# A change to a kernel

A Trainium2 kernel in raw Bass. Each change is traced through the code before it is run; then its result is given, and at the end why.

## The inputs

From the reference program:

~~~python
kernel_name = 'mk_gnn_preln_d1_gnn_r8_69c336'
_drawn_inputs = setup_inputs
def setup_inputs(seed: int=0):
    np.random.seed(seed)
    _w = jnp.asarray
    def _rec_inputs():
        import jax
        import jax.numpy as jnp
        _gk = jax.random.key(seed)
        x = -0.0003713 + 1 * jax.random.normal(jax.random.fold_in(_gk, 1), (12500, 128), jnp.float32)
        _s = jax.random.randint(jax.random.fold_in(_gk, 2), (100000,), 0, 12500, jnp.int32)
        _d = jax.random.randint(jax.random.fold_in(_gk, 3), (100000,), 0, 12500, jnp.int32)
        _loop = jnp.arange(12500, dtype=jnp.int32)
        src = jnp.concatenate([_s, _d, _loop])
        dst = jnp.concatenate([_d, _s, _loop])
        _o = jnp.argsort(dst, stable=True)
        src = src[_o]
        dst = dst[_o]
        return (x, src, dst)
    x, src, dst = _rec_inputs()
    def _L0_gnn_setup():
        import jax, jax.numpy as jnp
        import numpy as np
        N = 12500
        E = 100000
        IN = 128
        OUT = 128
        def layer_norm(x, g, b, eps=1e-05):
            m = x.mean(-1, keepdims=True)
            v = jnp.mean((x - m) ** 2, axis=-1, keepdims=True)
            return (x - m) * jax.lax.rsqrt(v + eps) * g + b
        key = jax.random.key(seed)
        ks = jax.random.split(key, 8)
        s = 1.0 / np.sqrt(IN)
        x = jax.random.normal(ks[0], (N, IN), jnp.float32)
        edge_index = jax.random.randint(ks[1], (2, E), 0, N)
        batch = jnp.zeros((N,), jnp.int32)
        W1a = jax.random.normal(ks[2], (IN, IN), jnp.float32) * s
        W1b = jax.random.normal(ks[3], (IN, IN), jnp.float32) * s
        ln1_g = jnp.ones((IN,), jnp.float32)
        ln1_b = jnp.zeros((IN,), jnp.float32)
        ln2_g = jnp.ones((IN,), jnp.float32)
        ln2_b = jnp.zeros((IN,), jnp.float32)
        w = jnp.ones((IN,), jnp.float32)
        W2a = jax.random.normal(ks[4], (IN, 2 * IN), jnp.float32) * (1.0 / np.sqrt(2 * IN))
        W2b = jax.random.normal(ks[5], (OUT, IN), jnp.float32) * s
        return {'x': x, 'edge_index': edge_index, 'batch': batch, 'W1a': W1a, 'W1b': W1b, 'ln1_g': ln1_g, 'ln1_b': ln1_b, 'w': w, 'ln2_g': ln2_g, 'ln2_b': ln2_b, 'W2a': W2a, 'W2b': W2b}
    _L0_gnn_all = _L0_gnn_setup()
    _L0_gnn_in = {k: v for k, v in _L0_gnn_all.items() if k in ('W1a', 'W1b', 'ln1_g', 'ln1_b', 'w', 'ln2_g', 'ln2_b', 'W2a', 'W2b')}
    del _L0_gnn_all
    return {'x': x, 'src': src, 'dst': dst, 'L0_gnn_W1a': _L0_gnn_in['W1a'], 'L0_gnn_W1b': _L0_gnn_in['W1b'], 'L0_gnn_ln1_g': _L0_gnn_in['ln1_g'], 'L0_gnn_ln1_b': _L0_gnn_in['ln1_b'], 'L0_gnn_w': _L0_gnn_in['w'], 'L0_gnn_ln2_g': _L0_gnn_in['ln2_g'], 'L0_gnn_ln2_b': _L0_gnn_in['ln2_b'], 'L0_gnn_W2a': _L0_gnn_in['W2a'], 'L0_gnn_W2b': _L0_gnn_in['W2b']}
def setup_inputs(seed=0):
    import zlib
    import numpy as np
    out = dict(_drawn_inputs(seed))
    spreads = {'L0_gnn_ln1_g': (1.0, 0.2),
     'L0_gnn_ln1_b': (0.0, 0.1),
     'L0_gnn_w': (1.0, 0.2),
     'L0_gnn_ln2_g': (1.0, 0.2),
     'L0_gnn_ln2_b': (0.0, 0.1)}
    factors = {}
    for name, (base, spread) in spreads.items():
        noise = np.random.default_rng([zlib.crc32(name.encode()), seed]).standard_normal(out[name].shape)
        drawn = base * np.exp(spread * noise) if base else spread * noise
        out[name] = jnp.asarray(drawn.astype(out[name].dtype))
    for name, factor in factors.items():
        out[name] = (out[name] * factor).astype(out[name].dtype)
    return out
~~~

## The kernel

This version passes the check below. Parts that the changes do not touch are left out, as marked.

~~~python
import math
from contextlib import ExitStack
import concourse.bass as bass
from concourse import mybir
F32 = mybir.dt.float32
BF16 = mybir.dt.bfloat16
F16 = mybir.dt.float16
I32 = mybir.dt.int32
ALU = mybir.AluOpType
ACT = mybir.ActivationFunctionType
AX = mybir.AxisListType
ds = bass.ds
P = 128
EPS = 1e-5
BATCH = 7
DN = 14
DWIN = 12
DCOL = 128
STRIDE = 136
CH = 6
NCH = 6
NPRE = 6
RAWS = 71
WIN = 64
PER = DN + CH * NCH
TICKS = CH * NCH
HALF = TICKS // 2
WIDTH = 704
ROW = 386
def gnn_kernel(nc, x, src, dst, W1a, W1b, ln1_g, ln1_b, w, ln2_g, ln2_b, W2a, W2b, out):
    N, D = x.shape
    E, = src.shape
    NT = -(-N // P)
    NPAD = NT * P
    LAST = N - (NT - 1) * P
    ET = -(-E // P)
    EB = -(-ET // P)
    NB = NT // BATCH
    FULL = E // P
    TAIL = E - FULL * P
    PRE = NPRE * CH
    NP = (ET - PRE) // PER
    REST = ET - PRE - NP * PER
    NM = NPRE + NP * NCH
    NS = NM + -(-REST // CH)
# ... lines 46 to 56 stand in the diff
        if s < NM:
            return PRE + (s - NPRE) // NCH * PER + DN + (s - NPRE) % NCH * CH
        return PRE + NP * PER + (s - NM) * CH
# ... lines 60 to 63 left out
    def begins(r):
        return PRE + TICKS * r
    def raw_of(s, k):
        g, last = divmod(s - NPRE, NCH // 2)
# ... lines 68 to 104 left out
    after = {}
    for t in range(done[NP - 1], NT):
        after[t] = T_LAST + 5
# ... lines 108 to 114 left out
    before = [None] * NT
    for t in range(NT):
        turn[t] = lane[:t + 1].count(lane[t])
        before[t] = max((i for i in range(t) if lane[i] == lane[t]), default=None)
# ... lines 119 to 122 left out
    def sums_after(t):
        r = next((r for r in range(NP) if done[r + 1] > t), NP)
        if r < NP:
            return added["dense", r], r % 2, origin[r]
# ... lines 127 to 147 stand in the diff
        end = (b + 1) * BATCH * ROW // 2 - (NT * ROW // 2 - NT * D)
        return min(NB - 3, (end - 1) // (BATCH * D)) + 1 if end > 0 else 0
    def combine_tick(r):
        return begins(r + 1)
    table = nc.dram_tensor("messages", [NPAD, D], F32, kind="Internal").ap()
    with ExitStack() as ctx:
        def sb(name, shape, dt=F32):
            return ctx.enter_context(nc.sbuf_tensor(name, shape, dt))
        def sem(name):
            return ctx.enter_context(nc.semaphore(name))
        def part(whole, at, *shape):
            size = 1
            for n in shape:
                size *= n
            a = whole[:, at:at + size]
            names = "abc"[:len(shape)]
            return a.rearrange(f"p ({' '.join(names)}) -> p {' '.join(names)}", **dict(zip(names, shape)))
        TAB = NT * ROW // 2
        XOFF = TAB - NT * D
        mem = sb("mem", [P, TAB + NRAW * D])
        parts = mem[:, 0:TAB].bitcast(BF16).rearrange("p (t c) -> p t c", c=ROW)
        x_flat = mem[:, XOFF:TAB]
        x_all = part(mem, XOFF, NT, D)
# ... lines 171 to 187 stand in the diff
        xn, hn, hT, z1, aT, z2, fT, hid, res = (lane_buffers(i) for i in range(9))
        src_raw = part(gh, 0, EB, P).bitcast(I32)
        src_f = part(gh, EB * P, EB, P)
        dst_raw = part(nodes, 0, EB, P).bitcast(I32)
        dst_f = part(nodes, EB * P, EB, P)
        w_nat = part(nodes, 2 * EB * P, 5, P)
# ... lines 194 to 206 stand in the diff
        key = sb("key", [P, EB * P])
        key_low = idx[:, :].bitcast(F32)
        idx_dense = idx[:, PRE:PRE + NP * PER].rearrange("p (r k) -> p r k", k=PER)[:, :, 0:DN]
        low_dense = key_low[:, PRE:PRE + NP * PER].rearrange("p (r k) -> p r k", k=PER)[:, :, 0:DN]
        off_i = sb("off_i", [1, ND], I32)
        base_i = sb("base_i", [1, NP + NS], I32)
# ... lines 213 to 219 stand in the diff
        ones = sb("ones", [P, P])
        iota_r = sb("iota_r", [P, NT * DWIN], F16)
        iota_l = sb("iota_l", [P, P], BF16)
# ... lines 223 to 250 left out
        ps = ctx.enter_context(nc.psum_tensor("ps", [P, 8, 512], F32))
        flat = ps[:, :, :].rearrange("p b c -> p (b c)")
        psT = [flat[:, 0:BATCH * P], flat[:, 1024:1024 + BATCH * P]]
        psR = [flat[:, 2048:2048 + BATCH * P], flat[:, 3072:3072 + BATCH * P]]
# ... lines 255 to 261 stand in the diff
        pEh, pEr, pD, pDc = (ps[:, 7, i * P:(i + 1) * P] for i in range(4))
        pDD = ps[:, 7, 2 * P:4 * P].rearrange("p (k n) -> p k n", k=2)
        src_pad, dst_pad, x_pad = sem("src_pad"), sem("dst_pad"), sem("x_pad")
        src_in, dst_in = sem("src_in"), sem("dst_in")
        w_in, vec_in = sem("w_in"), sem("vec_in")
        ident_zero, consts, iota_set, iota_cast = sem("ident_zero"), sem("consts"), sem("iota_set"), sem("iota_cast")
        src_cast, dst_cast = sem("src_cast"), sem("dst_cast")
# ... lines 269 to 275 stand in the diff
        acc_zero = sem("acc_zero")
        x_in = [sem("x_in0"), sem("x_in1")]
        m_stats, m_joined, m_var, m_std, m_rstd, m_norm = (sem(n) for n in ("m_stats", "m_joined", "m_var", "m_std", "m_rstd", "m_norm"))
        m_h, m_hT, m_hTs, m_r, m_relu = (sem(n) for n in ("m_h", "m_hT", "m_hTs", "m_r", "m_relu"))
        r_out = [sem("r_out0"), sem("r_out1")]
        c_high, c_rest, c_mid, c_low = (sem(n) for n in ("c_high", "c_rest", "c_mid", "c_low"))
        r_set, built, taken, applied = sem("r_set"), sem("built"), sem("taken"), sem("applied")
        d_summed, spot_set, d_turned = sem("d_summed"), sem("spot_set"), sem("d_turned")
        got = [[sem(f"got{q}_{k}") for k in range(CH)] for q in range(4)]
        gathers_begun = sem("gathers_begun")
        hot_made, hot_ready, chunk_used = sem("hot_made"), sem("hot_ready"), sem("chunk_used")
        sums_set = sem("sums_set")
        xn_in = [sem(f"xn_in{i}") for i in range(4)]
        first_in, x_src_in = sem("first_in"), sem("x_src_in")
        e_var, e_std, e_rstd, e_norm, e_hs, e_turned, e_copied, e_made, e_msg = (
            sem(n) for n in ("e_var", "e_std", "e_rstd", "e_norm", "e_hs", "e_turned", "e_copied", "e_made", "e_msg"))
        u_h, u_hT, u_hTs = sem("u_h"), sem("u_hT"), sem("u_hTs")
        u_sums = sem("u_sums")
        u_raw, u_small, u_var, u_std, u_scale, u_z1, u_z1T, u_aT, u_y = (
            sem(n) for n in ("u_raw", "u_small", "u_var", "u_std", "u_scale", "u_z1", "u_z1T", "u_aT", "u_y"))
        u_var2, u_std2, u_scale2, u_z2, u_z2T, u_fT, u_hid, u_hids, u_o, u_res = (
            sem(n) for n in ("u_var2", "u_std2", "u_scale2", "u_z2", "u_z2T", "u_fT", "u_hid", "u_hids", "u_o", "u_res"))
        res_out = [sem(f"res_out{i}") for i in range(4)]
        g_idx, g_row, g_got, g_turned, g_copied, g_sum = (
            sem(n) for n in ("g_idx", "g_row", "g_got", "g_turned", "g_copied", "g_sum"))
# ... lines 301 to 303 left out
        block = ctx.enter_context(nc.Block())
        @block.sync
        def _(sp):
# ... lines 307 to 353 left out
            sp.wait_ge(x_in[1], 16 * (NB // 2 - 1))
            sp.wait_ge(x_pad, 1)
            sp.dma_start(x_all[:, NT - BATCH:NT - 1, :], x[(NT - BATCH) * P:(NT - 1) * P, :]
                         .rearrange("(t p) d -> p t d", p=P)).then_inc(x_in[1], 16)
            sp.dma_start(x_all[0:LAST, NT - 1, :], x[(NT - 1) * P:N, :]).then_inc(x_in[1], 16)
# ... lines 359 to 363 left out
            def load_tile(t, q, last=False):
                rows = LAST if last else P
                sp.dma_start(xn[q][0:rows, :], x[ds(t * P, rows), :]).then_inc(xn_in[q], 16)
            def store_tile(t, q, last=False):
                rows = LAST if last else P
                sp.wait_ge(u_res, t + 1)
                sp.dma_start(out[ds(t * P, rows), :], res[q][0:rows, :]).then_inc(res_out[q], 16)
            sp.wait_ge(flag_set, 1)
            flag = sp.value_load(flag_i[0:1, 0:1], min_val=0, max_val=1)
            with sp.If(flag == 0):
                load_tile(0, 0)
                load_tile(1, 1)
# ... lines 376 to 382 stand in the diff
                    store_tile(t, lane[t], last=t == NT - 1)
                    for i in range(t + 1, NT):
                        if before[i] == t:
                            load_tile(i, lane[i], last=i == NT - 1)
                for q in range(4):
                    sp.wait_ge(res_out[q], 16 * lane.count(q))
            with sp.Else():
                sp.dma_start(drow[:, :], dst[0:P].rearrange("(o e) -> o e", o=1)).then_inc(g_row, 16)
                with sp.Fori(1, FULL) as j:
                    sp.wait_ge(g_sum, j)
                    sp.dma_start(drow[:, :], dst[ds(j * P, P)].rearrange("(o e) -> o e", o=1)).then_inc(g_row, 16)
                sp.wait_ge(g_sum, FULL)
                sp.dma_start(drow[:, 0:TAIL], dst[FULL * P:E].rearrange("(o e) -> o e", o=1)).then_inc(g_row, 16)
# ... lines 396 to 407 left out
                for q in range(2):
                    sp.wait_ge(res_out[q], 16 * (NT // 2))
        @block.gpsimd
        def _(pool):
# ... lines 412 to 422 left out
            for g in range(NRAW):
                if g == NR0:
                    pool.wait_ge(idx_set, 1)
                index = idx_first[:, g % 2, g // 2:g // 2 + 1] if g < NR0 else idx[:, raw_tile(g):raw_tile(g) + 1]
# ... lines 427 to 434 stand in the diff
                    in_offset=bass.IndirectOffsetOnAxis(ap=index, axis=0))
            def gather_chunk(s):
                for k in range(chunk_tiles(s)):
                    if raw_of(s, k) is None:
                        at = chunk_first(s) + k
                        gather(s, k, idx[:, at:at + 1]).then_inc(got[s % 4][k], 16)
            for q in range(2):
                pool.wait_ge(r_out[q], 16 * (NB // 2))
# ... lines 443 to 464 left out
        def _(pe):
            pe.wait_ge(consts, 3)
            pe.wait_ge(src_cast, 1)
            def turn_edges(f, turned):
                for b in range(EB):
                    last = nc.tensor.transpose(flat[:, b * P:(b + 1) * P], f[:, b, :], ident[:, :])
# ... lines 471 to 473 left out
            for k in range(len(weights)):
                last = nc.tensor.transpose(flat[:, 2048 + k * P:2048 + (k + 1) * P], w_nat[:, k, :], ident[:, :])
# ... lines 476 to 478 left out
            def turn_h(i, q):
# ... lines 480 to 483 left out
                for k in range(BATCH):
                    last = nc.tensor.transpose(psT[q][:, k * P:(k + 1) * P], hb[:, q, k, :], ident[:, :])
                last.then_inc(m_hT, 1)
            def multiply_h(i, q):
# ... lines 488 to 491 left out
                for k in range(BATCH):
                    last = nc.tensor.matmul(psR[q][:, k * P:(k + 1) * P], hTb[:, q, k * P:(k + 1) * P], W1aT,
                                            start=True, stop=True)
                last.then_inc(m_r, 1)
# ... lines 496 to 502 left out
            pe.wait_ge(m_relu, NB)
# ... lines 504 to 506 left out
            by_period = key[0:1, PRE:PRE + NP * PER].rearrange("p (r k) -> p r k", k=PER)
            nc.tensor.matmul(ps[:, 6, 0:ND], ones[0:1, :], by_period[:, :, 0:DN], start=True, stop=True)
            nc.tensor.matmul(ps[:, 5, 0:NP * NCH], ones[0:1, :], by_period[:, :, DN:PER:CH], start=True, stop=True)
            nc.tensor.matmul(ps[:, 4, 0:NPRE], ones[0:1, :], key[0:1, 0:PRE:CH], start=True, stop=True)
# ... lines 511 to 517 stand in the diff
                pe.wait_ge(u_h, t + 1)
                if earlier is not None:
                    pe.wait_ge(u_res, earlier + 1)
                nc.tensor.transpose(pT[q], hn[q], ident[:, :]).then_inc(u_hT, 1)
# ... lines 522 to 542 left out
            def turn_raw(g):
                pe.wait_ge(e_hs, g + 1)
                if g >= 2:
                    pe.wait_ge(sums_set, added["dense", g // 2 - 1])
# ... lines 547 to 550 left out
            def begin_chunk(s):
                pe.wait_ge(hot_ready, s + 1)
                if s >= 2:
                    pe.wait_ge(sums_set, added["chunk", s - 2])
                nc.tensor.matmul(psC[s % 2], ones[:, :], hot_sum[:, s % 4, :], start=True, stop=True)
            def add_tile(s, k):
# ... lines 557 to 561 left out
                last = nc.tensor.matmul(psS[s % 2], gat[:, s % 4, k * D:(k + 1) * D], hot[:, s % 4, k, :],
                                        start=k == 0, stop=k == n - 1)
                if k == n - 1:
# ... lines 565 to 589 stand in the diff
                pe.wait_ge(spot_set, r + 1)
                pe.wait_ge(e_msg, min(2 * r + 2, NRAW))
                nc.tensor.matmul(pD, d_sum[:, 0:D], spot[:, :], start=True, stop=True)
                nc.tensor.matmul(pDc, d_sum[:, D:2 * D], spot[:, :], start=True, stop=True).then_inc(d_turned, 1)
            flag = pe.value_load(flag_i[0:1, 0:1], min_val=0, max_val=1)
            with pe.If(flag == 0):
                for p in range(TICKS_ALL):
# ... lines 597 to 601 left out
                    for t, o in nodes_at(p):
                        q = lane[t]
                        if o == 0:
                            if q > 1:
                                pe.wait_ge(taken, NBUILD)
                            turn_node_h(t, q, before[t])
                        if o == 1:
                            count, side, first = sums_after(t)
                            pe.wait_ge(sums_set, count)
                            at = t * P - first
# ... lines 612 to 621 left out
                            project(t, q)
                    g, o = divmod(p - PRE, HALF)
                    if 0 <= g < NRAW and o == 6:
# ... lines 625 to 632 stand in the diff
                    for r in range(NP):
                        if p == combine_tick(r) + 2:
                            place(r)
            with pe.Else():
                def turn_tile(j, first):
# ... lines 638 to 640 left out
                    nc.tensor.transpose(ps[:, 0, 0:P], gat[:, 0, 0:P], ident[:, :]).then_inc(g_turned, 1)
# ... lines 642 to 656 left out
        def _(act):
# ... lines 658 to 662 left out
            def normalise(i, q):
# ... lines 664 to 667 left out
                for k in range(BATCH):
                    t = b * BATCH + k
                    last = nc.scalar.activation(hb[:, q, k, :], x_flat[:, ds(t * D, D)], ACT.Relu,
                                                scale=rs_all[:, ds(t, 1)], bias=nm_all[:, ds(t, 1)])
# ... lines 672 to 706 left out
            def high_part(b):
                if covered(b):
                    act.wait_ge(c_low, covered(b))
                nc.scalar.copy(part_of(b, 0), messages(b)).then_inc(c_high, 1)
            def mid_part(b):
                act.wait_ge(c_rest, b + 1)
                nc.scalar.copy(part_of(b, 1), messages(b)).then_inc(c_mid, 1)
            def columns_of(batch):
                return nc.values_load_multi_w_load_instructions(
                    off_i[0:1, batch * DN:(batch + 1) * DN], engines=[mybir.EngineType.Activation],
                    min_val=0, max_val=STRIDE - DWIN, skip_runtime_bounds_check_because="the flag says that they are in range")[1]
# ... lines 718 to 731 stand in the diff
            def node_h(t, q, n):
                act.wait_ge(xn_in[q], 16 * n)
                nc.scalar.activation(hn[q], xn[q], ACT.Relu, scale=rs_all[:, ds(t, 1)],
                                     bias=nm_all[:, ds(t, 1)]).then_inc(u_h, 1)
            def keep_node_h(t, q, n):
                act.wait_ge(u_hT, t + 1)
                nc.scalar.copy(hT[q], pT[q]).then_inc(u_hTs, 1)
# ... lines 739 to 758 left out
            def raw_h(g):
                act.wait_ge(e_norm, g + 1)
                nc.scalar.activation(e_h[:, :], x_src[:, g, :], ACT.Relu,
                                     scale=e_sc[:, 1:2], bias=e_sc[:, 2:3]).then_inc(e_hs, 1)
            def raw_keep(g):
                act.wait_ge(e_turned, g + 1)
                nc.scalar.copy(e_hT[:, :], pEh).then_inc(e_copied, 1)
            def raw_relu(g):
                s = NPRE + g * (NCH // 2) + NCH // 2 - 1
                act.wait_ge(e_made, g + 1)
# ... lines 769 to 774 stand in the diff
            with act.If(flag == 0):
                for q in range(2):
                    act.wait_ge(r_out[q], 16 * (NB // 2))
                high_part(0)
                for p in range(TICKS_ALL):
# ... lines 780 to 786 stand in the diff
                        if o == 0:
                            keep_node_h(*at)
                        if o == 2:
                            std_sum(*at)
# ... lines 791 to 807 left out
                    if p in convert_at:
                        b = convert_at[p]
                        behind = b + 1 < NB and covered(b + 1) <= b
# ... lines 811 to 821 stand in the diff
                        act.wait_ge(c_low, NB)
            with act.Else():
                act.wait_ge(g_sum, ET)
# ... lines 825 to 829 left out
                        one_node(2 * i + q, q, i + 1)
        @block.vector
        def _(dve):
# ... lines 833 to 838 stand in the diff
            nc.vector.tensor_copy(src_f[:, :, :], src_raw[:, :, :]).then_inc(src_cast, 1)
            dve.wait_ge(src_turned, 1)
            nc.vector.tensor_copy(idx[:, :], flat[:, 0:EB * P]).then_inc(idx_set, 1)
# ... lines 842 to 847 left out
            nc.vector.tensor_copy(iota_r[:, :], iota_f[:, :]).then_inc(iota_cast, 1)
            def base_at(s):
                return ND + (s - NPRE if NPRE <= s < NM else NP * NCH + (s if s < NPRE else NPRE + s - NM))
            def find_keys():
                dve.wait_ge(dst_turned, 1)
                nc.vector.tensor_copy(key[:, :], flat[:, 0:EB * P]).then_inc(dst_set, 1)
                dve.wait_ge(idx_set, 1)
                nc.vector.tensor_scalar(parted, idx_dense, 7, None, ALU.arith_shift_right).then_inc(prep, 1)
# ... lines 856 to 858 left out
                nc.vector.tensor_copy(base_b[:, ND + NP * NCH:ND + NS], ps[:, 4, 0:NPRE + NS - NM]).then_inc(prep, 1)
                dve.wait_ge(prep, 2)
                by_period = key[:, PRE:PRE + NP * PER].rearrange("p (r k) -> p r k", k=PER)
                dense_b = base_b[:, 0:ND].rearrange("p (r j) -> p r j", j=DN)
                chunk_b = base_b[:, ND:ND + NP * NCH].rearrange("p (r c) -> p r c", c=NCH)
                nc.vector.tensor_tensor(off_b, dense_b, dense_b[:, :, 0:1].broadcast_to([P, NP, DN]),
                                        ALU.subtract).then_inc(prep, 1)
                dve.wait_ge(dst_set, 1)
                nc.vector.tensor_tensor(by_period[:, :, 0:DN], by_period[:, :, 0:DN], dense_b, ALU.subtract)
                for c in range(NCH):
                    a = DN + c * CH
                    nc.vector.tensor_tensor(by_period[:, :, a:a + CH], by_period[:, :, a:a + CH],
                                            chunk_b[:, :, c:c + 1].broadcast_to([P, NP, CH]), ALU.subtract)
# ... lines 872 to 879 stand in the diff
                                      base_b[0:1, ND + NP * NCH:ND + NP * NCH + NPRE])
                nc.vector.tensor_scalar(rel[:, ND + NP * NCH + NPRE:ND + NS], base_b[0:1, ND + NP * NCH + NPRE:ND + NS],
                                        shift_o[:, NP:NP + 1], None, ALU.subtract)
                nc.vector.memset(bad[:, :], 0.0).then_inc(prep, 1)
# ... lines 884 to 922 stand in the diff
            def find_places():
                nc.vector.tensor_scalar(past, off_b, iota_p[:, 0:1], None, ALU.is_le).then_inc(pos_made, 1)
                dve.wait_ge(pos_made, 1)
                nc.vector.tensor_scalar(off_b[:, :, 0], off_b[:, :, DN - 1], float(DWIN), iota_p[:, 0:1],
                                        ALU.add, ALU.is_le).then_inc(pos_made, 1)
                nc.vector.tensor_reduce(pos[:, :], past, AX.X, ALU.add).then_inc(pos_made, 1)
                dve.wait_ge(pos_made, 3)
                nc.vector.scalar_tensor_tensor(out=pos[:, :], in0=off_b[:, :, 0], scalar=float(2 * P), in1=pos[:, :],
                                               op0=ALU.mult, op1=ALU.subtract).then_inc(pos_made, 1)
                dve.wait_ge(pos_made, 4)
                nc.vector.tensor_scalar(pos[:, :], pos[:, :], iota_p[:, 0:1], 1.0, ALU.add, ALU.add).then_inc(pos_made, 1)
# ... lines 934 to 937 left out
            def set_diagonals():
                dve.wait_ge(vec_in, 16 * len(vectors))
                dve.wait_ge(consts, 3)
                nc.vector.tensor_scalar(vec2[:, 0:1], vec[:, 2:3], 1.0, None, ALU.add).then_inc(vec_set, 1)
# ... lines 942 to 945 left out
            def spreads(i, q, extra=0):
                b = 2 * i + q
                dve.wait_ge(x_in[q], 16 * (i + 1) + extra)
                for k in range(BATCH):
                    last = nc.vector.bn_stats(st1[:, q, k, :], x_flat[:, ds((b * BATCH + k) * D, D)])
# ... lines 951 to 1004 left out
            def rest_of(b):
                dve.wait_ge(c_high, b + 1)
                nc.vector.tensor_tensor(messages(b), messages(b), part_of(b, 0), ALU.subtract).then_inc(c_rest, 1)
            def low_part(b):
                dve.wait_ge(c_mid, b + 1)
                nc.vector.tensor_tensor(part_of(b, 2), messages(b), part_of(b, 1), ALU.subtract)
                nc.vector.memset(parts[:, b * BATCH:(b + 1) * BATCH, 3 * D:3 * D + 1], 1.0).then_inc(c_low, 1)
# ... lines 1012 to 1024 stand in the diff
                if s >= 4:
                    dve.wait_ge(chunk_used, s - 3)
                nc.vector.tensor_tensor(hot[:, s % 4, 0:n, :], win.unsqueeze(1).broadcast_to([P, n, WIN]),
                                        key[:, a:a + n].unsqueeze(2).broadcast_to([P, n, WIN]),
                                        ALU.is_equal).then_inc(hot_made, 1)
            def ready_counts(s):
                dve.wait_ge(hot_made, s + 1)
                nc.vector.tensor_reduce(hot_sum[:, s % 4, :], hot[:, s % 4, 0:chunk_tiles(s), :].rearrange("p k w -> p w k"),
                                        AX.X, ALU.add).then_inc(hot_ready, 1)
            def add_chunk(s):
                side, count, at = chunk_period(s) % 2, added["chunk", s], NP + base_at(s) - ND
                at = dve.value_load(base_i[0:1, at:at + 1], min_val=0, max_val=WIDTH - WIN)
                dve.wait_ge(chunk_used, s + 1)
                dve.wait_ge(sums_set, count - 1)
# ... lines 1039 to 1045 stand in the diff
                if r == 0:
                    dve.wait_ge(pos_made, 5)
                nc.vector.tensor_scalar(spot[:, :], iota_n[:, :], pos[:, r:r + 1], None,
                                        ALU.is_equal).then_inc(spot_set, 1)
            def add_dense(r):
                side, count = r % 2, added["dense", r]
                at = dve.value_load(base_i[0:1, r:r + 1], min_val=0, max_val=WIDTH - P)
                dve.wait_ge(d_turned, r + 1)
                dve.wait_ge(sums_set, count - 1)
                nc.vector.tensor_tensor(both[:, side, :, ds(at, P)], both[:, side, :, ds(at, P)], pDD,
                                        ALU.add).then_inc(sums_set, 1)
            def shift(r):
# ... lines 1058 to 1060 left out
                dve.wait_ge(sums_set, count)
                nc.vector.tensor_copy(both[:, 1 - side, :, 0:WIDTH - gone], both[:, side, :, gone:WIDTH]).then_inc(sums_set, 1)
                nc.vector.memset(both[:, 1 - side, :, WIDTH - gone:WIDTH], 0.0).then_inc(sums_set, 1)
# ... lines 1064 to 1086 left out
            def agg_norm(t, q, n):
# ... lines 1088 to 1090 left out
                nc.vector.tensor_scalar(z1[q], pSum[q], mv2[:, q, 0:1], small[:, q, 4:5],
                                        ALU.subtract, ALU.mult).then_inc(u_z1, 1)
# ... lines 1093 to 1097 left out
            def mix_norm(t, q, n):
# ... lines 1099 to 1102 left out
                nc.vector.tensor_scalar(z2[q], pY[q], mv3[:, q, 0:1], small[:, q, 6:7],
                                        ALU.subtract, ALU.mult).then_inc(u_z2, 1)
            def residual(t, q, n):
# ... lines 1106 to 1109 left out
                nc.vector.tensor_tensor(res[q], pOut[q], xn[q], ALU.add).then_inc(u_res, 1)
            dve.wait_ge(flag_set, 1)
            flag = dve.value_load(flag_i[0:1, 0:1], min_val=0, max_val=1)
            for q in range(2):
                dve.wait_ge(r_out[q], 16 * (NB // 2))
            dve.wait_ge(w_turned, 1)
            with dve.If(flag == 0):
# ... lines 1117 to 1125 stand in the diff
                        if p % CH == 0 and 0 < p // CH < NS:
                            add_chunk(p // CH - 1)
                        if p == END:
# ... lines 1129 to 1137 left out
                        for t, o in nodes_at(p):
                            at = t, lane[t], turn[t]
# ... lines 1140 to 1154 left out
                        if p % CH == 1 and p // CH + 2 < NS:
                            ready_hot(p // CH + 2)
                        if p % CH == 2 and p // CH + 2 < NS:
# ... lines 1158 to 1166 stand in the diff
                        if b and covered(b) < b:
                            low_part(b - 1)
                        if b + 1 == NB or covered(b + 1) > b:
                            low_part(b)
            with dve.Else():
# ... lines 1172 to 1175 left out
                def add_edges(j, n):
                    dve.wait_ge(g_row, 16 * (j + 1))
                    dve.wait_ge(g_turned, j + 1)
                    nc.vector.tensor_copy(gT[:, :], ps[:, 0, 0:P]).then_inc(g_copied, 1)
                    dve.drain()
                    with dve.Fori(0, n) as e:
                        at = dve.value_load(drow[0:1, ds(e, 1)], min_val=0, max_val=N - 1)
# ... lines 1183 to 1186 left out
                with dve.Fori(0, FULL) as j:
                    nc.vector.tensor_copy(idx_now[:, 0:1], idx[:, ds(j, 1)]).then_inc(g_idx, 1)
# ... lines 1189 to 1216 left out
~~~

## The check

Each version is built for the chip and then run in the instruction-level simulator with its race detector on. The run must end, and the outputs must be finite and agree with the reference within bounds. A version can fail by a data race, a semaphore race, a deadlock, NaN or inf, wrong values, a read of memory that it has not written, or a refusal by the build. The simulator fills memory that was never written with NaN and refuses most reads of bytes that still belong to an earlier tile.

## Change 1, to the kernel above

~~~diff
--- before.py
+++ after.py
@@ -46,11 +46,11 @@
     ND = NP * DN
     NRAW = min(RAWS, 2 * NP)
     NR0 = 10
-    HI = (NT + NT // 2 % 2 + 1) // 2 // 2 * 2
-    HIS = ((0, HI), (HI, NT))
+    HI = -(-NT // 3)
+    HIS = ((0, HI), (HI, 2 * HI), (2 * HI, NT))
     END = PRE + NP * TICKS + REST
     assert D == P and NT % BATCH == 0 and NB % 2 == 0 and 0 < REST and TAIL and EB * P >= ET
-    assert all((b - a) % 2 == 0 and (b - a) // 2 * DWIN <= 512 for a, b in HIS)
+    assert HI * DWIN <= 512
     def chunk_first(s):
         if s < NPRE:
             return s * CH
@@ -127,21 +127,18 @@
         s = next((s for s in range(NM, NS) if settled(chunk_first(s) + chunk_tiles(s)) > t), NS - 1)
         return added["chunk", s], NP % 2, origin[NP]
     def build_of(b):
-        return b // (2 * DN), b // DN % 2, b % DN
-    NBUILD = 2 * DN * NP
-    build_tick = {b: (PRE - 1) * b // DN for b in range(DN)}
-    for b in range(DN, NBUILD):
-        half, j = b // DN - 1, b % DN
-        build_tick[b] = PRE + HALF * half + 1 + int(1.2 * j)
-    build_at = {p: b for b, p in build_tick.items()}
+        return b // (3 * DN), b // DN % 3, b % DN
+    NBUILD = 3 * DN * NP
+    build_at = {}
+    for b in range(NBUILD):
+        r, h, j = build_of(b)
+        p = begins(r - 1) + 14 + TICKS // 3 * h + TICKS // 3 * j // DN
+        build_at[p] = build_at.get(p, []) + [b]
     def applies_at(p):
         r, o = (p - PRE) // TICKS, (p - PRE) % TICKS
-        if 0 <= r < NP and 2 <= o < HALF:
-            i, n = o - 2, HALF - 2
-            return r, range(HI * i // n, HI * (i + 1) // n)
-        if 0 <= r < NP and o >= HALF:
-            i, n = o - HALF, HALF
-            return r, range(HI + (NT - HI) * i // n, HI + (NT - HI) * (i + 1) // n)
+        if 0 <= r < NP and o >= 2:
+            i, n = o - 2, TICKS - 2
+            return r, range(NT * i // n, NT * (i + 1) // n)
         return r, range(0)
     convert_at = {(PRE - 1) * b // NB: b for b in range(NB)}
     def covered(b):
@@ -171,17 +168,18 @@
         x_src = part(mem, TAB, NRAW, D)
         acc_full = mem[:, 0:NPAD]
         cnt_full = mem[0:1, NPAD:2 * NPAD]
-        blocks = sb("blocks", [P, HI * STRIDE])
-        A = blocks[:, :].bitcast(BF16).rearrange("p (h i c) -> p h i c", h=2, c=STRIDE)
+        blocks = sb("blocks", [P, NT * STRIDE // 2])
+        A = blocks[:, :].bitcast(BF16).rearrange("p (i c) -> p i c", c=STRIDE)
         gh = sb("gh", [P, 4 * CH * (D + WIN)])
         gat = part(gh, 0, 4, CH * D)
         hot = part(gh, 4 * CH * D, 4, CH, WIN)
         nodes = sb("nodes", [P, 4 * WIDTH + 18 * D])
         both = nodes[:, 0:4 * WIDTH].rearrange("p (s k n) -> p s k n", s=2, k=2)
         acc, cnt = both[:, :, 0, :], both[0:1, :, 1, :]
-        ones_hot = sb("ones_hot", [P, HI * DWIN + DN * P // 2])
-        R = ones_hot[:, 0:HI * DWIN].bitcast(BF16).rearrange("p (q c) -> p q c", q=2)
-        low = ones_hot[:, HI * DWIN:HI * DWIN + DN * P // 2].bitcast(BF16).rearrange("p (j c) -> p j c", j=DN)
+        RW = 3 * HI * DWIN // 2
+        ones_hot = sb("ones_hot", [P, RW + DN * P // 2])
+        R = ones_hot[:, 0:RW].bitcast(BF16).rearrange("p (q c) -> p q c", q=3)
+        low = ones_hot[:, RW:RW + DN * P // 2].bitcast(BF16).rearrange("p (j c) -> p j c", j=DN)
         def lane_buffers(i):
             return [part(nodes, 4 * WIDTH + (2 * i + q) * D, D) for q in range(2)] + \
                 [part(blocks, (2 * i + q) * D, D) for q in range(2)]
@@ -194,13 +192,13 @@
         base_b = nodes[:, 2 * EB * P + 5 * P:2 * EB * P + 5 * P + ND + NS]
         hb = part(blocks, 0, 2, BATCH, D)
         hTb = part(blocks, 2 * BATCH * D, 2, BATCH * P)
-        RB = HI * STRIDE - 2 * BATCH * D
+        RB = NT * STRIDE // 2 - 2 * BATCH * D
         rb = part(blocks, RB, 2, BATCH * D)
         iota_f = blocks[:, RB:RB + NT * DWIN]
         parted = part(blocks, 4 * BATCH * D, NP, DN).bitcast(I32)
         off_b = part(blocks, 4 * BATCH * D + ND, NP, DN)
-        past = part(blocks, 4 * BATCH * D + 2 * ND, NP, DN)
-        assert 4 * BATCH * D + 3 * ND <= RB
+        past = part(ones_hot, ND + NS + 1, NP, DN)
+        assert 4 * BATCH * D + 2 * ND <= RB and 2 * ND + NS + 1 <= RW + DN * P // 2
         rel = ones_hot[0:1, 0:ND + NS]
         hot_sum = sb("hot_sum", [P, 4, WIN])
         idx = sb("idx", [P, EB * P], I32)
@@ -213,7 +211,7 @@
         shift_o = sb("shift_o", [1, NP + 1])
         idx_first = sb("idx_first", [P, 2, NR0 // 2], I32)
         idx_now = sb("idx_now", [P, 1], I32)
-        bad = sb("bad", [P, 16])
+        bad, limit, hit = (sb(n, [P, 16]) for n in ("bad", "limit", "hit"))
         flag_i = sb("flag_i", [1, 1], I32)
         pos = sb("pos", [P, NP])
         ident = sb("ident", [P, P])
@@ -255,7 +253,7 @@
         psS = [ps[:, q, 0:WIN] for q in range(2)]
         psC = [ps[:, q, WIN:2 * WIN] for q in range(2)]
         psSC = [ps[:, q, 0:2 * WIN].rearrange("p (k n) -> p k n", k=2) for q in range(2)]
-        psA = ps[:, 2:4, :]
+        psA = [ps[:, 2 + q, :] for q in range(2)]
         psD = ps[0:DCOL, 4, 0:3 * D + 1]
         pSum, pY, pOut, pT = ([ps[:, bank, a:a + P] for bank in (5, 6, 2, 3)] for a in (0, 128, 256, 384))
         pCnt = [ps[:, bank, 256:257] for bank in (5, 6, 2, 3)]
@@ -269,7 +267,7 @@
         src_turned, dst_turned = sem("src_turned"), sem("dst_turned")
         idx_set, dst_set = sem("idx_set"), sem("dst_set")
         base_sent, prep, pos_made, low_made = sem("base_sent"), sem("prep"), sem("pos_made"), sem("low_made")
-        a_zero = sem("a_zero")
+        a_zero, rest_zero = sem("a_zero"), sem("rest_zero")
         bad_set, bad_summed, flag_set = sem("bad_set"), sem("bad_summed"), sem("flag_set")
         w_turned, w_set = sem("w_turned"), sem("w_set")
         vec_set, diag_set = sem("vec_set"), sem("diag_set")
@@ -376,7 +374,7 @@
                 late = next(t for t in range(NT) if lane[t] > 1)
                 for t in range(NT):
                     if start[t] + 20 > start[late] and (t == 0 or start[t - 1] + 20 <= start[late]):
-                        sp.wait_ge(applied, 2 * NP)
+                        sp.wait_ge(applied, 3 * NP)
                         for i in range(late, NT):
                             if before[i] is None:
                                 load_tile(i, lane[i], last=i == NT - 1)
@@ -427,8 +425,6 @@
                 nc.gpsimd.indirect_dma_start(
                     out=x_src[:, g, :], out_offset=None, in_=x,
                     in_offset=bass.IndirectOffsetOnAxis(ap=index, axis=0)).then_inc(x_src_in, 16)
-            pool.wait_ge(m_r, NB)
-            nc.gpsimd.memset(blocks[:, 0:HI * STRIDE // 2], 0.0).then_inc(a_zero, 1)
             def gather(s, k, index):
                 return nc.gpsimd.indirect_dma_start(
                     out=gat[:, s % 4, k * D:(k + 1) * D], out_offset=None, in_=table,
@@ -511,7 +507,7 @@
             nc.tensor.matmul(ps[:, 4, NPRE:NPRE + NS - NM], ones[0:1, :], key[0:1, PRE + NP * PER:ET:CH],
                              start=True, stop=True).then_inc(base_sent, 1)
             pe.wait_ge(bad_set, 1)
-            nc.tensor.matmul(ps[0:1, 7, 0:1], ones[:, 0:1], bad[:, 8:9], start=True, stop=True).then_inc(bad_summed, 1)
+            nc.tensor.matmul(ps[0:1, 7, 0:1], ones[:, 0:1], hit[:, 13:14], start=True, stop=True).then_inc(bad_summed, 1)
             pe.wait_ge(diag_set, 2)
             pe.wait_ge(flag_set, 1)
             def turn_node_h(t, q, earlier=None):
@@ -565,25 +561,23 @@
                     last.then_inc(chunk_used, 1)
             def build(b):
                 batch, h, j = build_of(b)
-                n = (HIS[h][1] - HIS[h][0]) // 2 * DWIN
+                n = (HIS[h][1] - HIS[h][0]) * DWIN
                 pe.wait_ge(r_set, b + 1)
-                if b:
-                    pe.wait_ge(taken, b)
-                for i in range(2):
-                    last = nc.tensor.matmul(psA[:, i, 0:n], low[:, j, :], R[:, b % 2, i * n:(i + 1) * n],
-                                            start=True, stop=True)
-                last.then_inc(built, 1)
+                if b >= 2:
+                    pe.wait_ge(taken, b - 1)
+                nc.tensor.matmul(psA[b % 2][:, 0:n], low[:, j, :], R[:, b % 3, 0:n],
+                                 start=True, stop=True).then_inc(built, 1)
             def apply(r, hi):
-                h = hi >= HI
-                if hi in (0, HI):
-                    pe.wait_ge(taken, 2 * DN * r + DN * (h + 1))
+                h = hi // HI
+                if hi % HI == 0:
+                    pe.wait_ge(taken, 3 * DN * r + DN * (h + 1))
                 if hi == 0 and r:
                     pe.wait_ge(d_summed, r)
                 if r == 0 and hi % BATCH == 0:
                     pe.wait_ge(c_low, hi // BATCH + 1)
-                last = nc.tensor.matmul(psD, A[:, int(h), hi - HIS[h][0], 0:DCOL], parts[:, hi, 0:3 * D + 1],
+                last = nc.tensor.matmul(psD, A[:, hi, 0:DCOL], parts[:, hi, 0:3 * D + 1],
                                         start=hi == 0, stop=hi == NT - 1)
-                if hi in (HI - 1, NT - 1):
+                if hi + 1 == HIS[h][1]:
                     last.then_inc(applied, 1)
             def place(r):
                 pe.wait_ge(d_summed, r + 1)
@@ -625,8 +619,8 @@
                         turn_raw(g)
                     if 0 <= g < NRAW and o == 8:
                         multiply_raw(g)
-                    if p in build_at:
-                        build(build_at[p])
+                    for b in build_at.get(p, ()):
+                        build(b)
                     r, his = applies_at(p)
                     for hi in his:
                         apply(r, hi)
@@ -718,14 +712,18 @@
             def take_block(b, at):
                 batch, h, j = build_of(b)
                 hi0, hi1 = HIS[h]
-                n = (hi1 - hi0) // 2
+                n = (hi1 - hi0) * DWIN
                 act.wait_ge(built, b + 1)
                 if batch:
-                    act.wait_ge(applied, 2 * batch - 1 + h)
+                    act.wait_ge(applied, 3 * batch - 2 + h)
                 elif j == 0:
-                    act.wait_ge(a_zero, h + 1)
-                nc.scalar.copy(A[:, h, 0:2 * n, ds(at, DWIN)].rearrange("p (b i) c -> p b i c", b=2),
-                               psA[:, :, 0:n * DWIN].rearrange("p b (i c) -> p b i c", c=DWIN)).then_inc(taken, 1)
+                    act.wait_ge(a_zero, 1)
+                    if h:
+                        act.wait_ge(rest_zero, h)
+                if j:
+                    act.wait_ge(taken, b)
+                nc.scalar.copy(A[:, hi0:hi1, ds(at, DWIN)],
+                               psA[b % 2][:, 0:n].rearrange("p (i c) -> p i c", c=DWIN)).then_inc(taken, 1)
             def take_sums(t, q, n):
                 nc.scalar.copy(acc[:, q, 0:P], acc_full[:, ds(t * P, P)]).then_inc(u_sums, 1)
                 nc.scalar.copy(cnt[:, q, 0:P], cnt_full[:, ds(t * P, P)]).then_inc(u_sums, 1)
@@ -769,6 +767,12 @@
                 if s >= 4:
                     act.wait_ge(chunk_used, s - 3)
                 nc.scalar.activation(gat[:, s % 4, (CH - 1) * D:CH * D], pEr, ACT.Relu).then_inc(e_msg, 1)
+            act.wait_ge(m_r, NB)
+            nc.scalar.activation(blocks[:, 0:4 * BATCH * D], ones[:, 0:1].broadcast_to([P, 4 * BATCH * D]),
+                                 ACT.Identity, scale=0.0).then_inc(a_zero, 1)
+            act.wait_ge(dst_turned, 1)
+            nc.scalar.activation(both.rearrange("p s k n -> p (s k n)"), ones[:, 0:1].broadcast_to([P, 4 * WIDTH]),
+                                 ACT.Identity, scale=0.0).then_inc(sums_set, 1)
             act.wait_ge(vec_in, 16 * len(vectors))
             act.wait_ge(flag_set, 1)
             flag = act.value_load(flag_i[0:1, 0:1], min_val=0, max_val=1)
@@ -780,7 +784,7 @@
                     for t, o in nodes_at(p + 2):
                         if o == 0:
                             if lane[t] > 1:
-                                act.wait_ge(applied, 2 * NP)
+                                act.wait_ge(applied, 3 * NP)
                             node_h(t, lane[t], turn[t])
                     for t, o in nodes_at(p):
                         at = t, lane[t], turn[t]
@@ -811,11 +815,11 @@
                         if behind:
                             high_part(b + 1)
                         mid_part(b)
-                    if p in build_at:
-                        batch, h, j = build_of(build_at[p])
+                    for block in build_at.get(p, ()):
+                        batch, h, j = build_of(block)
                         if h == 0 and j == 0:
                             columns = columns_of(batch)
-                        take_block(build_at[p], columns[j])
+                        take_block(block, columns[j])
                     if p in convert_at and b + 1 < NB and not behind:
                         high_part(b + 1)
                     if p == PRE - 1:
@@ -833,6 +837,9 @@
             nc.vector.memset(ones[:, :], 1.0).then_inc(consts, 1)
             nc.vector.memset(eps[:, :], EPS).then_inc(consts, 1)
             nc.vector.memset(dst_raw[:, EB - 1, :], N).then_inc(dst_pad, 1)
+            limits = (WIN, WIN, WIN, DWIN, WIDTH - WIN + 1, STRIDE - DWIN + 1, DWIN + 1, DCOL, WIDTH - P + 1, 0, 0, 0, 1)
+            for i, n in enumerate(limits):
+                nc.vector.memset(limit[:, i:i + 1], float(n))
             for r in range(NP + 1):
                 nc.vector.memset(shift_o[:, r:r + 1], float(origin[r]))
             dve.wait_ge(src_in, 48)
@@ -872,8 +879,7 @@
                 for s in (*range(NPRE), *range(NM, NS)):
                     tiles, at = key[:, chunk_first(s):chunk_first(s) + chunk_tiles(s)], base_at(s)
                     nc.vector.tensor_scalar(tiles, tiles, base_b[:, at:at + 1], None, ALU.subtract)
-                nc.vector.tensor_tensor(rel[:, 0:ND].rearrange("p (r j) -> p r j", j=DN), dense_b[0:1, :, :],
-                                        shift_o[:, 0:NP].unsqueeze(2).broadcast_to([1, NP, DN]), ALU.subtract)
+                nc.vector.tensor_tensor(rel[:, 0:NP], dense_b[0:1, :, 0], shift_o[:, 0:NP], ALU.subtract)
                 nc.vector.tensor_tensor(rel[:, ND:ND + NP * NCH].rearrange("p (r c) -> p r c", c=NCH), chunk_b[0:1, :, :],
                                         shift_o[:, 0:NP].unsqueeze(2).broadcast_to([1, NP, NCH]), ALU.subtract)
                 nc.vector.tensor_copy(rel[:, ND + NP * NCH:ND + NP * NCH + NPRE],
@@ -884,39 +890,34 @@
                 dve.wait_ge(prep, 4)
                 nc.vector.tensor_tensor(off_b, off_b, iota_n[:, 0:DN].unsqueeze(1).broadcast_to([P, NP, DN]),
                                         ALU.add).then_inc(prep, 1)
-                nc.vector.tensor_copy(base_i[:, 0:NP], rel[:, 0:ND].rearrange("p (r j) -> p r j", j=DN)[:, :, 0])
+                nc.vector.tensor_copy(base_i[:, 0:NP], rel[:, 0:NP])
                 nc.vector.tensor_copy(base_i[:, NP:NP + NS], rel[:, ND:ND + NS])
                 first_tiles, last_tiles = key[:, 0:PRE], key[:, PRE + NP * PER:ET]
                 nc.vector.tensor_reduce(bad[:, 0:1], by_period[:, :, DN:PER], AX.XY, ALU.max)
                 nc.vector.tensor_reduce(bad[:, 1:2], last_tiles, AX.X, ALU.max)
-                nc.vector.tensor_reduce(bad[:, 10:11], first_tiles, AX.X, ALU.max)
-                nc.vector.tensor_reduce(bad[:, 2:3], by_period[:, :, 0:DN], AX.XY, ALU.max)
-                nc.vector.tensor_reduce(bad[0:1, 3:4], rel[:, ND:ND + NS], AX.X, ALU.max)
-                nc.vector.tensor_reduce(bad[0:1, 5:6], rel[:, 0:ND], AX.X, ALU.max)
-                nc.vector.tensor_reduce(bad[:, 6:7], key[:, 0:ET], AX.X, ALU.min)
-                nc.vector.tensor_reduce(bad[0:1, 7:8], rel[:, 0:ND + NS], AX.X, ALU.min)
+                nc.vector.tensor_reduce(bad[:, 2:3], first_tiles, AX.X, ALU.max)
+                nc.vector.tensor_reduce(bad[:, 3:4], by_period[:, :, 0:DN], AX.XY, ALU.max)
+                nc.vector.tensor_reduce(bad[0:1, 4:5], rel[:, ND:ND + NS], AX.X, ALU.max)
+                nc.vector.tensor_reduce(bad[0:1, 8:9], rel[:, 0:NP], AX.X, ALU.max)
+                nc.vector.tensor_reduce(bad[:, 9:10], key[:, 0:ET], AX.X, ALU.min)
+                nc.vector.tensor_reduce(bad[0:1, 10:11], rel[:, ND:ND + NS], AX.X, ALU.min)
+                nc.vector.tensor_reduce(bad[0:1, 11:12], rel[:, 0:NP], AX.X, ALU.min)
                 dve.wait_ge(prep, 5)
                 nc.vector.tensor_copy(off_i[:, :].rearrange("p (r j) -> p r j", j=DN), off_b[0:1, :, :])
-                nc.vector.tensor_reduce(bad[0:1, 4:5], off_b[0:1, :, DN - 1], AX.X, ALU.max)
+                nc.vector.tensor_reduce(bad[0:1, 5:6], off_b[0:1, :, DN - 1], AX.X, ALU.max)
                 nc.vector.tensor_tensor(past[:, :, 1:DN], off_b[:, :, 1:DN], off_b[:, :, 0:DN - 1], ALU.subtract)
                 nc.vector.tensor_tensor(past[:, :, 0], off_b[:, :, DN - 1], by_period[:, :, DN - 1], ALU.add).then_inc(prep, 1)
                 dve.wait_ge(prep, 6)
                 nc.vector.scalar_tensor_tensor(out=by_period[:, :, 0:DN], in0=parted, scalar=float(DWIN),
                                                in1=by_period[:, :, 0:DN], op0=ALU.mult, op1=ALU.add)
-                nc.vector.tensor_reduce(bad[:, 9:10], past[:, :, 1:DN], AX.XY, ALU.min)
-                nc.vector.tensor_reduce(bad[:, 11:12], past[:, :, 1:DN], AX.XY, ALU.max)
-                nc.vector.tensor_reduce(bad[:, 12:13], past[:, :, 0], AX.X, ALU.max).then_inc(prep, 1)
+                nc.vector.tensor_reduce(bad[:, 12:13], past[:, :, 1:DN], AX.XY, ALU.min)
+                nc.vector.tensor_reduce(bad[:, 6:7], past[:, :, 1:DN], AX.XY, ALU.max)
+                nc.vector.tensor_reduce(bad[:, 7:8], past[:, :, 0], AX.X, ALU.max).then_inc(prep, 1)
                 dve.wait_ge(prep, 7)
-                checks = ((0, WIN, ALU.is_ge), (1, WIN, ALU.is_ge), (10, WIN, ALU.is_ge), (2, DWIN, ALU.is_ge),
-                          (3, WIDTH - WIN + 1, ALU.is_ge), (4, STRIDE - DWIN + 1, ALU.is_ge), (11, DWIN + 1, ALU.is_ge),
-                          (12, DCOL, ALU.is_ge), (5, WIDTH - P + 1, ALU.is_ge), (6, 0, ALU.is_lt), (7, 0, ALU.is_lt),
-                          (9, 1, ALU.is_lt))
-                for n, (m, limit, beyond) in enumerate(checks):
-                    if n:
-                        dve.wait_ge(prep, 7 + n)
-                    nc.vector.scalar_tensor_tensor(out=bad[:, 8:9], in0=bad[:, m:m + 1], scalar=float(limit),
-                                                   in1=bad[:, 8:9], op0=beyond, op1=ALU.add).then_inc(prep, 1)
-                dve.wait_ge(prep, 7 + len(checks))
+                nc.vector.tensor_tensor(hit[:, 0:9], bad[:, 0:9], limit[:, 0:9], ALU.is_ge)
+                nc.vector.tensor_tensor(hit[:, 9:13], bad[:, 9:13], limit[:, 9:13], ALU.is_lt).then_inc(prep, 1)
+                dve.wait_ge(prep, 8)
+                nc.vector.tensor_reduce(hit[:, 13:14], hit[:, 0:13], AX.X, ALU.add)
                 dve.drain().then_inc(bad_set, 1)
                 dve.wait_ge(bad_summed, 1)
                 nc.vector.tensor_scalar(flag_i[:, :], ps[0:1, 7, 0:1], 1.0, None, ALU.min).then_inc(flag_set, 1)
@@ -1012,13 +1013,13 @@
             def ready_block(b):
                 batch, h, j = build_of(b)
                 (hi0, hi1), at = HIS[h], PRE + batch * PER + j
-                if b >= 2:
-                    dve.wait_ge(built, b - 1)
+                if b >= 3:
+                    dve.wait_ge(built, b - 2)
                 if b == 0:
                     dve.wait_ge(low_made, 2)
                 if h == 0:
                     nc.vector.tensor_scalar(low[:, j, :], iota_l[:, :], key_low[:, at:at + 1], None, ALU.is_equal)
-                nc.vector.tensor_scalar(R[:, b % 2, 0:(hi1 - hi0) * DWIN], iota_r[:, hi0 * DWIN:hi1 * DWIN],
+                nc.vector.tensor_scalar(R[:, b % 3, 0:(hi1 - hi0) * DWIN], iota_r[:, hi0 * DWIN:hi1 * DWIN],
                                         key[:, at:at + 1], None, ALU.is_equal).then_inc(r_set, 1)
             def ready_hot(s):
                 n, a = chunk_tiles(s), chunk_first(s)
@@ -1039,7 +1040,7 @@
                 nc.vector.tensor_tensor(both[:, side, :, ds(at, WIN)], both[:, side, :, ds(at, WIN)], psSC[s % 2],
                                         ALU.add).then_inc(sums_set, 1)
             def sum_dense(r):
-                dve.wait_ge(applied, 2 * r + 2)
+                dve.wait_ge(applied, 3 * r + 3)
                 nc.vector.tensor_reduce(d_sum[:, 0:D], psD[:, 0:3 * D].rearrange("p (k d) -> p d k", k=3), AX.X, ALU.add)
                 nc.vector.tensor_copy(d_sum[:, D:2 * D], psD[:, 3 * D:3 * D + 1].broadcast_to([DCOL, D])).then_inc(d_summed, 1)
             def ready_spot(r):
@@ -1117,9 +1118,10 @@
                 for s in range(2):
                     ready_hot(s)
                     ready_counts(s)
-                nc.vector.memset(both, 0.0).then_inc(sums_set, 1)
                 part_sources()
                 find_places()
+                dve.wait_ge(pos_made, 5)
+                nc.vector.memset(blocks[:, 4 * BATCH * D:RB], 0.0).then_inc(rest_zero, 1)
                 dve.wait_ge(x_src_in, 16 * NRAW)
                 for p in range(-1, TICKS_ALL):
                     if p >= 0:
@@ -1158,9 +1160,9 @@
                             ready_counts(p // CH + 2)
                     if p == PRE - 1:
                         dve.wait_ge(c_low, NB)
-                        nc.vector.memset(blocks[:, HI * STRIDE // 2:HI * STRIDE], 0.0).then_inc(a_zero, 1)
-                    if p + 1 in build_at:
-                        ready_block(build_at[p + 1])
+                        nc.vector.memset(blocks[:, RB:NT * STRIDE // 2], 0.0).then_inc(rest_zero, 1)
+                    for b in build_at.get(p + 1, ()):
+                        ready_block(b)
                     if p in convert_at:
                         b = convert_at[p]
                         rest_of(b)
~~~

### Trace

1. Hunks in order.
- Geometry: HI and HIS become thirds, with a new assert.
- Schedule: `build_of`, NBUILD, `build_at` (now lists of blocks) and `applies_at`.
- Memory: `blocks`, A, R (three slots), `low`, RB; `past` moves to `ones_hot`; `limit` and `hit` are new.
- PSUM: `psA` becomes two one-bank views, banks 2 and 3.
- Semaphores: `rest_zero` is new; `applied` counts 3 per period.
- Pool: the `m_r` wait and its memset go.
- PE: flag sum reads `hit[:, 13:14]`; `build` and `apply` rewritten.
- ACT: `take_block` rewritten; zeroing of `blocks` and `both` added.
- DVE: limit memsets, flag checks, `ready_block`, `sum_dense`, `both` memset removed, `rest_zero` memsets added.

2. Numbers. N=12500 gives NT=98; ET=1661, EB=13, NB=14, PRE=36, PER=50, NP=32, REST=25, NM=198, NS=203, ND=448. HI=33, HIS=(0,33),(33,66),(66,98). 33*12=396, within 512. NBUILD=1344.

3. Space and layout. `blocks` is 98*68=6664 floats (was 6800). RW=594, so R has 3 slots of 396 bf16 and `low` spans 594..1490. `blocks` and `ones_hot` shrink by 568 bytes together while `limit` and `hit` add 128, so the total falls. RB=6664-1792=4872; `iota_f` ends at 6048. `parted` is 3584..4032 and `off_b` 4032..4480, below RB. `past` is 652..1100 of `ones_hot`, past `rel` (0..651).

4. Does `past` collide with `low`? `low[:, 0]` is 594..658, so yes by address. The last reader of `past` is the `tensor_reduce` into `pos`, incrementing `pos_made`; DVE executes `dve.wait_ge(pos_made, 5)` before the tick loop, and the first `ready_block` lies inside that loop. Ordered.

5. Build schedule. For r=0, h=0 the base tick is 36-36+14=14, and 12*j//14 yields 0,0,1,2,3,4,5,6,6,7,8,9,10,11. Hence ticks 14..25 for h=0, 26..37 for h=1, 38..49 for h=2. For r=1 the base is 50, directly after. Blocks stay in increasing order, at most two per tick. The last tick is PRE+1080+49=PRE+1129, before the last apply at PRE+1151.

6. Apply schedule. hi runs 98*i//34 for i=0..33. hi=32 falls at i=11 (o=13), hi=65 at i=22 (o=24), hi=97 at i=33 (o=35). Next-batch takes start at o=14, 26 and 38, each after its third was applied. `act.wait_ge(applied, 3 * batch - 2 + h)` for batch 1 gives 1,2,3, matching increments at hi=32,65,97 through `if hi + 1 == HIS[h][1]`. Apply's wait is 42r+14(h+1): 14, 28, 42 for r=0. It starts at p=38, with h=0 built by 25. `hi % HI == 0` is true at 0, 33, 66 only, and `hi // HI` tops out at 2. `sum_dense` waits 3r+3, the full period.

7. Slots. R: block b reuses the slot of b-3; `dve.wait_ge(built, b - 2)` means builds 0..b-3 are complete. `low[:, j]` is rewritten at h=0 of the next batch, 14 builds after its last reader, covered by the same wait. psA: build b reuses the bank of b-2; `pe.wait_ge(taken, b - 1)` covers blocks 0..b-2. PE writes one bank while ACT reads the other, so the collision that the Trainium skill's PSUM page describes needs a shared bank and does not arise. The lane 2 and 3 views in banks 2 and 3 wait for `taken` NBUILD. The earlier use by edge transposes was drained by DVE's `key` copy before any `r_set`.

8. Could the cross-engine waits form a cycle? ACT tick p can stall in `mid_part` on `c_rest`, which DVE makes after its `ready_block` for p+1. Worst case: p+1 holds b and b+1. `ready_block(b+1)` needs build b-2, which needs blocks to b-4 taken. Tick p holds only b-1, so b-2 and older belong to ticks up to p-1, already issued by PE and ACT. The second build of a double needs block b-1 taken, also an earlier tick. No cycle.

9. Zeroing A. Thirds in floats: 0..2244, 2244..4488, 4488..6664. ACT zeroes 0..3584 (`a_zero`), DVE 3584..4872 (`rest_zero` 1) and 4872..6664 (`rest_zero` 2). For j=0 the takes wait `a_zero` 1 and `rest_zero` h: h=1 needs the first DVE part, h=2 both. The second DVE memset is at p=35, the h=2 takes from 38. Its `c_low` NB wait closes, since `convert_at` ends at 35*13//14=32. Could ACT zero `hb` or `hTb` too early? `act.wait_ge(m_r, NB)` follows every matmul on `hTb`, and the transposes of `hb` precede those on PE. The early DVE memset stops at RB, so it leaves `rb` alone, and `pos_made` 5 follows the last read of `off_b`.

10. Overlapping windows of successive j: their order now rests on `if j: act.wait_ge(taken, b)`, the preceding take finished. For j=0 of a later batch, `applied` orders it behind PE's reads, themselves behind the earlier takes.

11. `both` is zeroed on ACT. Bytes: nodes 0..2816, over `dst_raw` 0..1664 and part of `dst_f` 1664..3328. `dst_turned` follows the transposes that read `dst_f`; `w_nat` (3328) and `base_b` (3968) are untouched. DVE no longer writes it, so is its first add ordered? `add_chunk` waits `sums_set` at `count - 1`; the table `added` is left out, but the removed memset contributed one count and ACT contributes one in its place. DVE increments only after that wait, so no other increment can satisfy it.

12. Operands. `Identity` with scale 0.0 on `ones` gives zero; `ones` is written before PE passes `consts` 3, and `m_r` carries that order to ACT. The ACT copy reads PSUM fp32 and writes SBUF bf16: legal. Shapes are 33x12 on both sides, 32x12 for the last third.

13. Pool's removed wait: chunk gathers still follow `r_out`, which lies behind the relu and hence `m_r`. The removed memset was its only printed dependent.

14. Flag. `limits` has 13 values: columns 0..8 compare `is_ge`, 9..12 `is_lt`. The `bad` columns match in turn: windows 0..2 against 64, 3 against 12, 4 against 641, 5 against 125, 6 against 13, 7 against 128, 8 against 577; minima 9..11 against 0, and 12 against 1. Rows that only partition 0 writes stay 0 from the memset and fail no test. `prep` 7 covers the reductions, `prep` 8 both comparisons. The final reduce has no increment of its own; `dve.drain().then_inc(bad_set, 1)` waits for the engine to go idle, as the PSUM page of the Trainium skill says of drain. `rel` 32..447 is now unwritten, and no printed line reads it: the copies and reductions use 0:NP and ND onward.

15. Weighing. No printed place fails. The riskiest new access is ACT's zeroing of `both` over `dst_f`, closed by `act.wait_ge(dst_turned, 1)`, with the early overlap of builds and conversion next, closed by steps 8 and 9. The remaining risk is left-out lines that wait on `applied`, `a_zero` or `sums_set`. The forecast is a pass.

Verdict before the run: it passes the check (chance of passing: 83 in 100).

### Result

The version passed the check. It also gave the right result on a Trainium2 chip.

## Why change 1 passed

A near version failed with a data race:

~~~text
RaceCondition: Single-core race (core 0)
WRITE(blocks) without proper synchronization with prior op WRITE(blocks) which is Activation instruction #142, but this WRITE is only synchronized with Activation instructions through #139.
Prior Instruction I-17955 : ACT TensorCopy out=[dt.bfloat16@blocks_set:R[Activation_tmp_17958][[13328, 128], [136, 33], [1, 12]]] in=[dt.float32@ps_set+1024:[[4096, 128], [1, 396]]]  update:S[taken]++1
Current Instruction I-17961 : ACT TensorCopy out=[dt.bfloat16@blocks_set:R[Activation_tmp_17964][[13328, 128], [136, 33], [1, 12]]] in=[dt.float32@ps_set+1536:[[4096, 128], [1, 396]]]  update:S[taken]++1
~~~

From that version to this one:

~~~diff
--- before.py
+++ after.py
@@ -721,4 +721,6 @@
                     if h:
                         act.wait_ge(rest_zero, h)
+                if j:
+                    act.wait_ge(taken, b)
                 nc.scalar.copy(A[:, hi0:hi1, ds(at, DWIN)],
                                psA[b % 2][:, 0:n].rearrange("p (i c) -> p i c", c=DWIN)).then_inc(taken, 1)
~~~

The easiest place to break is the order of successive `take_block` writes into A. In one third, consecutive j write the same rows at `ds(at, DWIN)`. The flag admits starts that differ by 1 to 12 columns, so 12-wide windows can overlap, and the later copy must land last.

In the kernel before the change, `if b:` with `pe.wait_ge(taken, b)` held build b until copy b-1 had finished. The ACT wait on `built` then ordered the copies. With two banks in `psA`, `pe.wait_ge(taken, b - 1)` proves only copies up to b-2. The line `act.wait_ge(taken, b)` under `if j:` restores the missing link. For j == 0 in a later batch, `applied` orders the copy behind PE's reads of that third.

The near version lacks that line. Its message names I-17955 and I-17961, both ACT copies into `blocks` over 33 rows, reading PSUM offsets 1024 and 1536, banks 2 and 3: consecutive blocks. "Only synchronized ... through #139" stops short of #142, the prior copy.

The deciding rule, from the message, is that issue order on ACT does not order two overlapping writes. The Trainium skill's PSUM page calls the ACT queue strict FIFO. The near version on the chip: not run.

The trace in hindsight. The forecast was right. Step 10 decided it: it names `if j: act.wait_ge(taken, b)` as the order of overlapping windows, and the near version's race confirms that. Step 7 set out the weaker `pe.wait_ge(taken, b - 1)`, which covers blocks 0..b-2.

Step 11 writes "Bytes" where its offsets (0..2816, 0..1664, 1664..3328) count 4-byte elements. Step 15 ranked the zeroing of `both` as the riskiest access; the near version broke at step 10's place instead.

Step 11 rested on the left-out table `added`, and step 15 kept doubts about left-out waits on `applied`, `a_zero` and `sums_set`. The passing run settles these for the checker, and the chip gave the right result.

To carry over. When one PSUM buffer becomes two and the producer's wait is relaxed by one, check whether that wait also ordered the consumer's successive overlapping SBUF writes, and find the wait that now does.
